# A change to a kernel

A Trainium2 kernel in Tile. Each change is traced through the code before it is run; then its result is given, and at the end why.

## The inputs

From the reference program:

~~~python
kernel_name = 'mk_gnn_resnorm_d2_gnn_r8_10e588'
~~~

The reference program's inputs, by name, type and shape:

~~~text
x: float32 [2500, 256]
src: int32 [82500]
dst: int32 [82500]
edge_type_8: int32 [82500]
edge_weight1: float32 [82500, 1]
L0_gnn_basis: float32 [2, 8, 256, 256]
L0_gnn_coeff: float32 [2, 8, 8]
L0_gnn_bias: float32 [2, 256]
L1_gnn_W_in: float32 [256, 256]
L1_gnn_b_in: float32 [256]
L1_gnn_W_agg: float32 [3, 256, 256]
L1_gnn_W_self: float32 [3, 256, 256]
L1_gnn_b_hid: float32 [3, 256]
L1_gnn_W_out: float32 [256, 256]
L1_gnn_b_out: float32 [256]
~~~

## The kernel

This version passes the check below. Parts that the changes do not touch are left out, as marked.

~~~python
import math
from contextlib import ExitStack
import numpy as np
import concourse.bass as bass
import concourse.tile as tile
from concourse import mybir
from concourse._compat import with_exitstack
F32 = mybir.dt.float32
F16 = mybir.dt.float16
F8 = mybir.dt.float8e4
U8 = mybir.dt.uint8
I32 = mybir.dt.int32
AF = mybir.ActivationFunctionType
OP = mybir.AluOpType
AX = mybir.AxisListType
PSUM = bass.MemoryType.PSUM
DRAM = bass.MemoryType.DRAM
P = 128
N = 2500
E = 82500
D = 256
R = 8
B = 8
EPS = 1e-5
NCH = -(-E // P)
LAST = E - (NCH - 1) * P
NT = -(-N // P)
TRI = [(0, 7), (2, 12), (5, 16)]
QUI = [(0, 7), (2, 12), (5, 16), (9, 20), (12, 25)]
TW, QW = 16, 25
NTRI, NQUI = NCH // 3, NCH // 5
assert NTRI * 3 == NCH and NQUI * 5 == NCH
GT = 8
NG = -(-NTRI // GT)
NKEY = -(-NTRI // 4) * 4
NKEYA = -(-NQUI // 2) * 2
NSL = -(-NCH // 4) * 4
NPAD = N + 28
DB = 512
NDB = -(-N // DB)
SC = 32.0
SW = 256.0
SN = 256.0
MARGIN = 4.8
GA = 15
SA = 6
HA = 10
CA = 4
GAP = 36
LAGA = 34
PARTS = [(0, 6), (6, 12), (12, 16)]
WHOLE, WP = 6.4, 4
BATCH = [(366, 8), (442, 14), (584, 6)]
PICKS = [range(100, 630, 26), [*range(12, 330, 29), *range(345, 600, 42)]]
PICK_ACT = [(), ()]
PSTEP = 1.1
PLEAD = int(NT * PSTEP) + 7
HEAD0 = 90
EARLY_SELF = [(j, o, 448 + 14 * (2 * j + o)) for j in range(3) for o in range(2)] + [(3, 0, 656), (3, 1, 659)]
def rows_of(t):
    return min(P, N - t * P)
def group_tiles():
    mean = E / N
    def dev(e):
        t = e / E
        return MARGIN * math.sqrt((E - N) * t * (1 - t)) + 40
    lo, hi = [], []
    for g in range(NG):
        e0, e1 = g * GT * 3 * P, min((g + 1) * GT * 3 * P, E) - 1
        lo.append(max(0, math.floor((e0 - dev(e0)) / mean) - 1) // P)
        hi.append((min(N, math.ceil((e1 + dev(e1)) / mean) + 2) - 1) // P)
    return lo, hi
TLO, THI = group_tiles()
NB = len(TRI) + len(QUI) + 1
NF = 2 * NT + 2 * NB + 3
def shape_constants():
    g = np.arange(NCH) // (GT * 3)
    crow = np.stack([np.array(TLO)[g] * P, np.array(THI)[g] * P])
    p = np.arange(P)
    ccol = np.concatenate([(p % TW)[:, None], (p[:, None] % 16 == np.arange(16)[None, :])], 1)
    cmax = np.array([b for _, b in TRI] + [b for _, b in QUI] + [P])
    cmin = np.array([a for a, _ in TRI] + [a for a, _ in QUI] + [0])
    return crow.astype(np.float32), ccol.astype(np.float32), np.concatenate([cmin, cmax]).astype(np.float32)
def bcast_rows(ap, n):
    return bass.AP(tensor=ap.tensor, offset=ap.offset, ap=[[0, P], [1, n]])
class Steps:
    def __init__(self):
        self.work = {}
        self.now = -1
    def at(self, step, fn, *args):
        assert step > self.now
        self.work.setdefault(step, []).append((fn, args))
    def soon(self, steps, fn, *args):
        self.work.setdefault(self.now + steps, []).insert(0, (fn, args))
    def run_until(self, step):
        while self.now < step:
            self.now += 1
            for fn, args in self.work.pop(self.now, ()):
                fn(*args)
def layernorm(nc, pool, y, n, eps):
    st = pool.tile([P, nc.vector.BN_STATS_DIM], F32, name="st")
    nc.vector.bn_stats(st[:n], y[:n])
    mv = pool.tile([P, nc.vector.BN_AGGR_DIM], F32, name="mv")
    nc.vector.bn_aggr(mv[:n], st[:n])
    sd = pool.tile([P, 1], F32, name="sd")
    nc.scalar.activation(sd[:n], mv[:n, 1:2], AF.Sqrt, bias=eps[:n])
    nc.vector.reciprocal(sd[:n], sd[:n])
    nc.vector.tensor_scalar(y[:n], y[:n], mv[:n, 0:1], sd[:n], op0=OP.subtract, op1=OP.mult)
def general(ctx, tc, x, srcT, dstT, etT, nrmT, basis, coeff, bias, w_in, b_in, w_agg, w_self, b_hid,
            w_out, b_out, out, x_d, h_d, x1_d):
    nc = tc.nc
    one = ctx.enter_context(tc.tile_pool(name="g_one", bufs=1))
    two = ctx.enter_context(tc.tile_pool(name="g_two", bufs=2))
    ps_s = ctx.enter_context(tc.tile_pool(name="g_ps_s", bufs=1, space=PSUM))
    ps_o = ctx.enter_context(tc.tile_pool(name="g_ps_o", bufs=1, space=PSUM))
    H = NT // 2
    iota = one.tile([P, H * P], F32, name="g_iota")
    nc.gpsimd.iota(iota, pattern=[[1, H * P]], base=0, channel_multiplier=0,
                   allow_small_or_imprecise_dtypes=True)
    iop = one.tile([P, 1], F32, name="g_iop")
    nc.gpsimd.iota(iop, pattern=[[0, 1]], base=0, channel_multiplier=1,
                   allow_small_or_imprecise_dtypes=True)
    ident = one.tile([P, P], F32, name="g_ident")
    nc.vector.tensor_scalar(ident, iota[:, :P], iop, None, op0=OP.is_equal)
    eps = one.tile([P, 1], F32, name="g_eps")
    nc.vector.memset(eps, EPS)
    zero = one.tile([P, 2 * D], F32, name="g_zero")
    nc.vector.memset(zero, 0.0)
    ones = one.tile([P, D], F32, name="g_ones")
    nc.vector.memset(ones, 1.0)
    src = one.tile([P, NCH], I32, name="g_src")
    nc.sync.dma_start(src, srcT)
    rel = one.tile([P, NCH], I32, name="g_rel")
    nc.sync.dma_start(rel, etT)
    dst_i = one.tile([P, NCH], I32, name="g_dsti")
    nc.sync.dma_start(dst_i, dstT)
    nrm = one.tile([P, NCH], F32, name="g_nrm")
    nc.sync.dma_start(nrm, nrmT)
    dst = one.tile([P, NCH], F32, name="g_dst")
    nc.vector.tensor_copy(dst, dst_i)
    srcf = one.tile([P, NCH], F32, name="g_srcf")
    nc.vector.tensor_copy(srcf, src)
    srcr = one.tile([P, NCH], I32, name="g_srcr")
    nc.vector.tensor_scalar(srcr, src, float(R), None, op0=OP.mult)
    nc.vector.tensor_add(rel, srcr, rel)
    W0 = one.tile([P, 2, 2, R, D], F32, name="g_W0")
    cb = one.tile([P, B, 2, R], F32, name="g_cb")
    for b in range(B):
        nc.sync.dma_start(cb[:, b], bcast_rows(coeff[16 * b], 2 * R).rearrange("p (l r) -> p l r", l=2))
    for l in range(2):
        for h in range(2):
            for b in range(B):
                bs = two.tile([P, D], F32, name="g_bs")
                nc.sync.dma_start(bs, basis[l, b, h * P:(h + 1) * P])
                for r in range(R):
# ... lines 156 to 161 left out
    W1 = one.tile([P, len(mats), 2, D], F32, name="g_W1")
# ... lines 163 to 165 left out
    bb = one.tile([P, len(rows), D], F32, name="g_bb")
    for k, m in enumerate(rows):
        nc.sync.dma_start(bb[:, k], bcast_rows(m, D))
    deg = one.tile([P, NT], F32, name="g_deg")
    def transposed(y, n):
        pt = ps_o.tile([P, 2, P], F32, name="g_pt")
        for f in range(2):
            nc.tensor.transpose(pt[:, f, :n], y[:n, f * P:(f + 1) * P], ident[:n, :n])
        yT = two.tile([P, 2, P], F32, name="g_yT")
        nc.vector.tensor_copy(yT[:, :, :n], pt[:, :, :n])
        return yT
    def segment_sum(table, ix, seg, weights, finish):
        for half in range(2):
            acc = ps_s.tile([P, H // 2, 2 * D], F32, name="g_acc")
            for k in range(H // 2):
                nc.tensor.matmul(acc[:, k], zero[:, :P], zero, start=True, stop=False, skip_group_check=True)
            def chunk(c, n):
                m = two.tile([P, 3], F32, name="g_m")
# ... lines 184 to 189 left out
                if table is not None:
                    o = two.tile([P, 1], I32, name="g_o")
                    nc.vector.tensor_copy(o[:n], ix[:n, c])
                    v = two.tile([P, D], F32, name="g_v")
# ... lines 194 to 196 left out
                S = two.tile([P, H, P], F32, name="g_S")
                nc.vector.tensor_scalar(S[:n].rearrange("p a b -> p (a b)"), iota[:n], m[:n, 0:1], m[:n, 1:2],
                                        op0=OP.is_equal, op1=OP.mult)
                for k in range(H):
                    nc.tensor.matmul(acc[:, k // 2, (k % 2) * D:(k % 2 + 1) * D], S[:n, k], v[:n],
                                     start=False, stop=False, skip_group_check=True)
            with tc.For_i(0, NCH - 1, 1) as i:
                chunk(bass.ds(i, 1), P)
# ... lines 205 to 207 left out
    def project(h):
        for t in range(NT):
            n = rows_of(t)
            y = two.tile([P, D], F32, name="g_y")
            nc.sync.dma_start(y[:n], h[t * P:t * P + n])
            yT = transposed(y, n)
            xr = two.tile([P, R, D], F32, name="g_xr")
            for r in range(0, R, 2):
                po = ps_o.tile([P, 2, D], F32, name="g_po")
# ... lines 217 to 221 left out
    def product(ins, n, b):
        po = ps_o.tile([P, D], F32, name="g_pm")
        for k, (yT, m) in enumerate(ins):
            for f in range(2):
                nc.tensor.matmul(po[:n], yT[:, f, :n], W1[:, m, f], start=(k + f == 0),
                                 stop=(k == len(ins) - 1 and f == 1))
        z = two.tile([P, D], F32, name="g_z")
        nc.vector.tensor_add(z[:n], po[:n], bb[:n, b])
        return z
    def end_rel(t, acc):
        n = rows_of(t)
        y = two.tile([P, D], F32, name="g_y")
# ... lines 234 to 238 left out
        xt = two.tile([P, D], F32, name="g_xt")
# ... lines 240 to 248 left out
    def end_degree(t, acc):
        nc.vector.tensor_scalar(deg[:, t:t + 1], acc[:, 0:1], 1.0, None, op0=OP.max)
    segment_sum(None, None, srcf, False, end_degree)
    nc.vector.reciprocal(deg, deg)
    def end_mean(t, acc):
        n = rows_of(t)
        y = two.tile([P, D], F32, name="g_y")
        nc.vector.tensor_scalar(y[:n], acc[:n], deg[:n, t:t + 1], None, op0=OP.mult)
        aT = transposed(y, n)
        xt = two.tile([P, D], F32, name="g_xt")
# ... lines 259 to 266 left out
        xt = two.tile([P, D], F32, name="g_xt")
# ... lines 268 to 271 left out
    for layer in range(3):
        segment_sum(h_d[(layer + 1) % 2], dst_i, srcf, False, end_mean)
@with_exitstack
def gnn_kernel(ctx, tc, x, srcT, dstT, etT, nrmT, dst3, dst5, dst5q, dstk, srcr, crow, ccol, cbnd,
# ... lines 276 to 278 left out
    dram = ctx.enter_context(tc.tile_pool(name="dram", bufs=1, space=DRAM))
    wr_d = dram.tile([2, 2, R, D, D], F16, name="wr_d")
    h1_d = dram.tile([N, D], F32, name="h1_d")
    x1_d = dram.tile([N, D], F32, name="x1_d")
    h2_d = dram.tile([N, D], F32, name="h2_d")
    xr_d = dram.tile([N, R, D], F32, name="xr_d")
    part_d = dram.tile([NDB, 2, P, DB], F32, name="part_d")
    self_d = dram.tile([NDB, 2, P, DB], F32, name="self_d")
    ideg_d = dram.tile([1, N], F32, name="ideg_d")
    xs_d = dram.tile([N, 2 * D], F16, name="xs_d")
    fl = ctx.enter_context(tc.tile_pool(name="fl", bufs=1, side="right"))
    ok = fl.tile([P, NF], F32, name="ok")
    bad = fl.tile([P, 1], I32, name="bad")
# ... lines 292 to 295 left out
    with tc.tile_pool(name="end", bufs=1) as end, tc.tile_pool(name="ps_end", bufs=1, space=PSUM) as ps_end:
        one = end.tile([P, P], F32, name="one")
        nc.vector.memset(one, 1.0)
        s = end.tile([P, 1], F32, name="s")
        nc.vector.reduce_sum(s, ok, axis=AX.X)
        ps = ps_end.tile([P, 1], F32, name="ps")
# ... lines 302 to 308 left out
def fast_path(ctx, tc, x, srcT, dstT, etT, nrmT, dst3, dst5, dst5q, dstk, srcr, crow, ccol, cbnd,
# ... lines 310 to 312 left out
    keep = ctx.enter_context(tc.tile_pool(name="keep", bufs=1, side="right"))
    AT = keep.tile([P, NT, NPAD], F8, name="AT")
    ATu = AT.bitcast(U8)
    ATi = AT.bitcast(I32)
    both = [keep.tile([P, NT, 2, D], F16, name="both%d" % k) for k in range(2)]
    ATz = AT.rearrange("p a b -> p (a b)").bitcast(F32)
    const = ctx.enter_context(tc.tile_pool(name="const", bufs=1))
    l0 = ctx.enter_context(ExitStack())
    edge = l0.enter_context(tc.tile_pool(name="edge", bufs=1))
    idx = edge.tile([P, NCH], I32, name="idx")
    HEAD = 48
    nc.sync.dma_start(idx[:, :HEAD], srcT[:, :HEAD])
    ident = const.tile([P, P], F32, name="ident")
    iota = const.tile([P, P], F32, name="iota")
    nc.gpsimd.iota(iota, pattern=[[1, P]], base=0, channel_multiplier=0,
                   allow_small_or_imprecise_dtypes=True)
    iotah = const.tile([P, P], F16, name="iotah")
    iota4 = const.tile([P, P, 4], F16, name="iota4")
    iop = const.tile([P, 1], F32, name="iop")
    nc.gpsimd.iota(iop, pattern=[[0, 1]], base=0, channel_multiplier=1,
                   allow_small_or_imprecise_dtypes=True)
    nc.scalar.activation(const.tile([P, 1], F32, name="root"), iop, AF.Sqrt)
    nodes = const.tile([P, NT], F32, name="nodes")
    nc.gpsimd.iota(nodes, pattern=[[P, NT]], base=-(N // 2), channel_multiplier=1,
                   allow_small_or_imprecise_dtypes=True)
    minus = const.tile([P, NT], F32, name="minus")
    one_c = const.tile([P, 1], F32, name="one_c")
    ccs = const.tile([P, 17], F32, name="ccs")
    eps = const.tile([P, 1], F32, name="eps")
    ones = const.tile([P, P], F16, name="ones")
    id16 = const.tile([P, P], F16, name="id16")
    sws = const.tile([2, P], F16, name="sws")
    b2 = const.tile([2, 3, D], F16, name="b2")
    gpool = l0.enter_context(tc.tile_pool(name="gpool", bufs=GA + 2))
    cpool = l0.enter_context(tc.tile_pool(name="cpool", bufs=6))
    h4pool = l0.enter_context(tc.tile_pool(name="h4pool", bufs=7))
    apool = l0.enter_context(tc.tile_pool(name="apool", bufs=2))
    rpool = l0.enter_context(tc.tile_pool(name="rpool", bufs=2))
    ps_a = l0.enter_context(tc.tile_pool(name="ps_a", bufs=2, space=PSUM))
    ps_t = l0.enter_context(tc.tile_pool(name="ps_t", bufs=1, space=PSUM))
    ps_acc = l0.enter_context(tc.tile_pool(name="ps_acc", bufs=2, space=PSUM))
    ps_h = l0.enter_context(tc.tile_pool(name="ps_h", bufs=1, space=PSUM))
    hpool = l0.enter_context(tc.tile_pool(name="hpool", bufs=2))
    nrm = edge.tile([P, NCH], F32, name="nrm")
    key = edge.tile([P, 3, NKEY], F16, name="key")
    key32 = edge.tile([P, HEAD0], F32, name="key32")
    bk = edge.tile([P, NG], F32, name="bk")
    W = edge.tile([P, 2, 2, R, D], F16, name="W")
    l01 = ExitStack()
    build = l01.enter_context(tc.tile_pool(name="build", bufs=1))
    spool = l01.enter_context(tc.tile_pool(name="spool", bufs=SA + 5))
    bwork = l01.enter_context(tc.tile_pool(name="bwork", bufs=8))
    ps_b = l01.enter_context(tc.tile_pool(name="ps_b", bufs=2, space=PSUM))
    iota2 = build.tile([P, NT * 13, 2], F16, name="iota2")
    nc.gpsimd.iota(iota2, pattern=[[1, NT * 13], [0, 2]], base=0, channel_multiplier=0,
                   allow_small_or_imprecise_dtypes=True)
    nrml = build.tile([P, NCH], F32, name="nrml")
    sl = build.tile([P, NSL], F16, name="sl")
    keyA = build.tile([P, 5, NKEYA], F16, name="keyA")
    bq = build.tile([1, NQUI], I32, name="bq")
    bmx = build.tile([P, NB], F32, name="bmx")
    bmn = build.tile([P, NB], F32, name="bmn")
    def mode(layer, c):
        if c in picked[layer]:
            return 2
        return layer + 1 if layer or c >= HEAD0 else 0
    assert HEAD0 % 6 == 0 and HEAD0 <= PICKS[0][0]
    gathered, picked = {}, [{c + k for c in PICKS[l] for k in range(2)} for l in range(2)]
    def gather(layer, c, table):
        if c in picked[layer]:
            return
        n = P if c < NCH - 1 else LAST
        g = gpool.tile([P, D], F32, name="g")
        if mode(layer, c) == 1:
            g = g.bitcast(F16)
            table = xs_d
        nc.gpsimd.indirect_dma_start(
            out=g[:n], out_offset=None, in_=table,
            in_offset=bass.IndirectOffsetOnAxis(ap=idx[:n, c:c + 1], axis=0))
        gathered[layer, c] = g
    for c in range(GA):
        gather(0, c, x)
    steps = Steps()
    S1 = NCH + GAP
    prep_ctx = ExitStack()
    prep = prep_ctx.enter_context(tc.tile_pool(name="prep", bufs=1))
    ti = prep.tile([P, NCH], I32, name="ti")
    tj = prep.tile([P, NCH], I32, name="tj")
    tb = prep.tile([P, NCH], I32, name="tb")
    rel3 = prep.tile([P, NCH], F32, name="rel3")
    def keys(c0, c1):
        s = slice(c0, c1)
        nc.sync.dma_start(ti[:, s], dstT[:, s])
        nc.sync.dma_start(tb[:, s], bcast_rows(dst3[c0:c1], c1 - c0))
        nc.sync.dma_start(tj[:, s], etT[:, s])
        nc.sync.dma_start(nrm[:, s], nrmT[:, s])
        if c0:
            nc.sync.dma_start(idx[:, s], srcT[:, s])
    def keys_1(c0, c1):
        s = slice(c0, c1)
        nc.vector.tensor_sub(rel3[:, s], ti[:, s], tb[:, s])
        for j, (a, b) in enumerate(TRI):
            s, k = slice(c0 + j, c1, 3), key[:, j, c0 // 3:c1 // 3]
            nc.vector.tensor_scalar(k, tj[:, s], float(b - a), float(a), op0=OP.mult, op1=OP.subtract)
            nc.vector.tensor_add(k, k, rel3[:, s])
        h = min(c1, HEAD0)
        nc.vector.tensor_copy(key32[:, c0:h].rearrange("p (i j) -> p j i", j=3), key[:, :, c0 // 3:h // 3])
        s = slice(c0, c1)
        nc.vector.tensor_scalar(nrm[:, s], nrm[:, s], SN, None, op0=OP.mult)
    def parts_of_norms():
        hi = tj.bitcast(F16)[:, :NCH]
        nc.vector.tensor_copy(hi, nrm)
        nc.vector.tensor_sub(nrml, nrm, hi)
# ... lines 426 to 436 left out
    cf = prep.tile([P, 2, R], F32, name="cf")
    nc.scalar.dma_start(cf.rearrange("p l r -> p (l r)"), coeff)
    mix = prep.tile([P, 2, R, 16], F32, name="mix")
# ... lines 440 to 442 left out
    def w_load(l, q):
        bs = stage[:, q % 4 * 4 * D:(q % 4 + 1) * 4 * D].bitcast(F32).rearrange("p (k o) -> p k o", k=2)
        nc.sync.dma_start(bs, basis[l].rearrange("b (i k) o -> (b i) k o", k=16)[:, 2 * q:2 * q + 2])
        return bs
    def w_mix(l, q, bs, pool, name):
        wo = stage[:, (16 + q % 2 * 4) * D:(20 + q % 2 * 4) * D].rearrange("p (q k o) -> p q k o", q=2, k=2)
        pw = pool.tile([P, 2, D], F32, name=name)
        nc.tensor.matmul(pw, mix[:, l].rearrange("p r i -> p (r i)"), bs, start=True, stop=True)
        steps.at(steps.now + (1 if l == 0 else 3), lambda: nc.scalar.mul(wo[:, 0], pw, SW))
        def low():
            nc.vector.scalar_tensor_tensor(wo[:, 1], pw, SW, wo[:, 0], op0=OP.mult, op1=OP.subtract)
            nc.sync.dma_start(wr_d[l].rearrange("t r (i k) o -> (r i) t k o", k=16)[:, :, 2 * q:2 * q + 2], wo)
        steps.at(steps.now + (2 if l == 0 else 5), low)
    def load_w(l):
        for t in range(2):
            for h in range(2):
                nc.sync.dma_start(W[:, t, h], wr_d[l, t, :, h * P:(h + 1) * P].rearrange("r p o -> p r o"))
    bss = [w_load(0, q) for q in range(4)]
    keys(HEAD, NCH)
    def w_first(q):
        w_mix(0, q, bss[q], ps_b, "pb")
        if q < 4:
            bss.append(w_load(0, q + 4))
        if q == 7:
            steps.at(steps.now + 3, load_w, 0)
    for q in range(8):
        steps.at(3 + 2 * q, w_first, q)
    tk = prep.tile([P, NG], I32, name="tk")
    br = both[1][0:1, 2:5].rearrange("p t q d -> p (t q d)").bitcast(F32).rearrange("p (k d) -> p k d", k=3)
    bp = both[1][0:1, 5:8].rearrange("p t q d -> p (t q d)").rearrange("p (q k d) -> p q k d", q=2, k=3)
    def biases():
        nc.vector.tensor_scalar(bp[:, 0], br, SC, None, op0=OP.mult)
        nc.vector.scalar_tensor_tensor(bp[:, 1], br, SC, bp[:, 0], op0=OP.mult, op1=OP.subtract)
        for q in range(2):
            nc.sync.dma_start(b2[q:q + 1], bp[:, q])
    def keys_2():
        keys_1(HEAD, NCH)
    def keys_3():
        nc.sync.dma_start(tk, dstk)
        nc.sync.dma_start(tb, bcast_rows(dst5, NCH))
        nc.sync.dma_start(bq, dst5q)
        nc.sync.dma_start(br[:, :2], bias[None])
        nc.sync.dma_start(br[:, 2], b_in[None])
    def keys_4():
        nc.vector.tensor_scalar(tj, idx, 127, None, op0=OP.bitwise_and)
        nc.vector.tensor_copy(sl[:, :NCH], tj)
        nc.vector.tensor_scalar(tj, idx, 7, None, op0=OP.logical_shift_right)
        nc.vector.tensor_sub(rel3, ti, tb)
        for j, (a, b) in enumerate(QUI):
            s, k = slice(j, NCH, 5), keyA[:, j, :NQUI]
            nc.vector.tensor_scalar(k, tj[:, s], float(b - a), float(a), op0=OP.mult, op1=OP.subtract)
            nc.vector.tensor_add(k, k, rel3[:, s])
        nc.vector.tensor_copy(bk, tk)
        nc.vector.tensor_scalar(bk, bk, ccs[:, 0:1], None, op0=OP.add)
    def check_row(row):
        nc.sync.dma_start(tb if row is dst3 else tb.bitcast(F32), bcast_rows(row, NCH))
    def check(k, m, k_max=None, k_min=None):
        for j in range(m):
            v = rel3[:, j:NCH:m]
            if k_max is not False:
                nc.vector.tensor_reduce(bmx[:, k + j:k + j + 1], v, axis=AX.X, op=OP.max)
            if k_min is not False:
                nc.vector.tensor_reduce(bmn[:, k + j:k + j + 1], v, axis=AX.X, op=OP.min)
    def checks(k):
# ... lines 507 to 513 left out
        elif k == 2:
            nc.vector.tensor_sub(rel3, ti, tb.bitcast(F32))
            check(8, 1, k_max=False)
            check_row(crow[1])
        elif k == 3:
            nc.vector.tensor_sub(rel3, ti, tb.bitcast(F32))
            check(8, 1, k_min=False)
            bnd = prep.tile([P, 2 * NB], F32, name="bnd")
            nc.sync.dma_start(bnd, bcast_rows(cbnd, 2 * NB))
            nc.vector.tensor_tensor(ok[:, 2 * NT:2 * NT + NB], bmn, bnd[:, :NB], op=OP.is_ge)
            nc.vector.tensor_tensor(ok[:, 2 * NT + NB:2 * NT + 2 * NB], bmx, bnd[:, NB:], op=OP.is_lt)
    NZ = NT * NPAD // 4
    ZA = 16
    def zero(k):
        n = NZ // ZA
        nc.scalar.memzero(ATz[:, k * n:(k + 1) * n])
# ... lines 530 to 537 left out
    for q in range(8):
        t = 24 * (q // 2 + 4) + 17 + q % 2 * 6
        steps.at(t - 6, lambda q=q: w2.append(w_load(1, q)))
        steps.at(t, lambda q=q: w_mix(1, q, w2[q], ps_t, "pt"))
    for k in range(4):
        steps.at(400 + 8 * k, checks, k)
# ... lines 544 to 548 left out
    def count_hot(c):
        if c % 4 == 0:
            ohs_[c // 4] = ohs = bwork.tile([P, P, 4], F16, name="ohs", bufs=3)
            nc.vector.tensor_tensor(ohs, iota4, sl[:, None, c:c + 4].to_broadcast([P, P, 4]), op=OP.is_equal)
        q, j = divmod(c, 5)
        if q % 2 == 0:
            a, b = QUI[j]
            w = NT * (b - a)
            ohd_[q // 2, j] = ohd = bwork.tile([P, NT * 13, 2], F16, name="ohd")
            nc.vector.tensor_tensor(ohd[:, :w], iota2[:, :w], keyA[:, None, j, q:q + 2].to_broadcast([P, w, 2]),
                                    op=OP.is_equal)
    def count_mm(c):
        n = P if c < NCH - 1 else LAST
        q, j = divmod(c, 5)
        a, b = QUI[j]
        if j == 0:
            pbs[q] = ps_b.tile([P, NT, QW], F32, name="pb")
        nc.tensor.matmul(pbs[q][:, :, a:b], ohs_[c // 4][:n, :, c % 4],
                         ohd_[q // 2, j][:n, :NT * (b - a), q % 2].rearrange("p (s d) -> p s d", s=NT),
                         start=(j == 0), stop=(j == 4), skip_group_check=True)
    def count_add(q):
        v = nc.vector.value_load(bq[0:1, q:q + 1], min_val=0, max_val=N)
        s = ATu[:, :, bass.ds(v, QW)]
        nc.vector.tensor_add(s, s, pbs.pop(q))
    def count_at(c):
        late = c - (NCH - LAGA - 2)
        return c + LAGA if late < 0 else NCH + 20 + late // 2
# ... lines 576 to 582 left out
    def split_x(t):
        n = rows_of(t)
        xs = build.tile([P, D], F32, name="xs", bufs=4)
        nc.sync.dma_start(xs[:n], x[t * P:t * P + n])
        steps.at(steps.now + 3, lambda: nc.scalar.mul(both[0][:n, t, 0], xs[:n], SC))
        def low():
            nc.vector.scalar_tensor_tensor(both[0][:n, t, 1], xs[:n], SC, both[0][:n, t, 0],
                                           op0=OP.mult, op1=OP.subtract)
            nc.sync.dma_start(xs_d[t * P:t * P + n], both[0][:n, t].rearrange("p q d -> p (q d)"))
        steps.at(steps.now + 4, low)
    for t in range(NT):
        steps.at(20 + 2 * t, split_x, t)
    def weighted(layer, c, rows):
        n = P if c < NCH - 1 else LAST
        gathered[layer, c] = g = cpool.tile([P, 2 * D], F16, name="cv")
        nc.scalar.mul(g[:n, :D], rows[:n], nrm[:n, c:c + 1])
        steps.at(steps.now + 1, lambda: nc.vector.scalar_tensor_tensor(
            g[:n, D:], rows[:n], nrm[:n, c:c + 1], g[:n, :D], op0=OP.mult, op1=OP.subtract))
    def pick(layer, c, s):
        st = {}
        def load():
            st["i"] = hpool.tile([P, 2 * P], I32, name="si", bufs=1)
            nc.sync.dma_start(st["i"], bcast_rows(srcr[c * P:(c + 2) * P], 2 * P))
        def shift():
            st["s"] = hpool.tile([P, 2 * P], F16, name="ss")
            nc.vector.tensor_scalar(st["s"], st["i"], float(-(N // 2)), None, op0=OP.add)
        def hot(t):
            n = rows_of(t)
            st[t] = oh = hpool.tile([P, 2 * P], F16, name="oh", bufs=8)
            if t in PICK_ACT[layer]:
                nc.scalar.activation(oh[:n], st["s"][:n], AF.Abs, bias=minus[:n, t:t + 1])
                nc.scalar.activation(oh[:n], oh[:n], AF.Relu, bias=one_c[:n], scale=-1.0 / SN)
            else:
                nc.vector.tensor_scalar(oh[:n], st["s"][:n], nodes[:n, t:t + 1], 1.0 / SN,
                                        op0=OP.is_equal, op1=OP.mult)
        def mm(t):
            n = rows_of(t)
            if t == 0:
                st["p"] = ps_h.tile([P, 2, D], F32, name="ph")
            oh = st.pop(t)
            for k in range(2):
                for q in range(2):
                    nc.tensor.matmul(st["p"][:, k], oh[:n, k * P:(k + 1) * P], both[layer][:n, t, q],
                                     start=(t == k == q == 0), stop=(t == NT - 1 and q == 1), skip_group_check=True)
        def out():
            for k in range(2):
                weighted(layer, c + k, st["p"][:, k])
# ... lines 630 to 632 left out
        for t in range(NT):
            steps.at(s + int(PSTEP * t), hot, t)
            steps.at(s + int(PSTEP * t) + 3, mm, t)
        steps.at(s + PLEAD - 3, out)
    for c in PICKS[0]:
        pick(0, c, c)
    for c in PICKS[1]:
        pick(1, c, S1 + c)
    tiles_of, first_group, last_group = [], {}, {}
# ... lines 642 to 646 left out
    def l0_layer(layer, s0, table, finalize):
        acc, agg, H_, S_, psA_ = {}, {}, {}, {}, {}
        def hot(i, j):
            w = R * (TRI[j][1] - TRI[j][0])
            H_[i, j] = H = h4pool.tile([P, R * 11, 4], F16, name="H")
            nc.vector.tensor_tensor(H[:, :w], iota4[:, :w], key[:, None, j, 4 * i:4 * i + 4].to_broadcast([P, w, 4]),
                                    op=OP.is_equal)
        def weigh(c):
# ... lines 655 to 657 left out
            if m == 0:
                S_[c] = S = spool.tile([P, R * 11], F32, name="S")
# ... lines 660 to 663 left out
            H = H_[k // 4, j][:n, :w, k % 4]
# ... lines 665 to 667 left out
            S = spool.tile([P, R * 11], F32, name="S").bitcast(F16).rearrange("p (q k) -> p q k", q=2)
# ... lines 669 to 674 left out
        def convert(c):
            weighted(layer, c, gathered[layer, c])
        def scatter(c):
# ... lines 678 to 681 left out
            if k % GT == 0 and j == 0:
                agg[g] = apool.tile([P, 2, 2 * R, P], F16, name="agg")
            if bt == 0 and j == 0:
                psA_[bank] = ps_a.tile([P, 2 * R, 2 * TW], F32, name="psA")
            G, S = gathered.pop((layer, c)), S_.pop(c)
            if mode(layer, c) == 0:
                pairs = [(G[:n], S[0])]
            else:
                G = [G[:n, :D], G[:n, D:]]
# ... lines 691 to 697 left out
            if j == 2 and (bt == 1 or k == NTRI - 1):
# ... lines 699 to 701 left out
                scale = 1.0 if layer else 1.0 / SN if c >= HEAD0 else SC / SN
                steps.soon(2, lambda: nc.scalar.mul(hi, ps, scale))
                steps.at(steps.now + 4, lambda: nc.vector.scalar_tensor_tensor(
                    lo, ps, scale, hi, op0=OP.mult, op1=OP.subtract))
        def transform(g, part, m, st):
            if part == 0:
                st["pt"] = ps_t.tile([P, D], F32, name="pt")
            for i in range(part * 2, part * 2 + 2):
                for q, t in ((0, 0), (0, 1), (1, 0)):
                    nc.tensor.matmul(st["pt"][:m], agg[g][:, q, i, :m], W[:, t, i // R, i % R],
                                     start=(i == 0 and q == t), stop=(i == 2 * R - 1 and q == 1))
            if part == 7:
                agg.pop(g)
        def select(g, m, st):
            for t in tiles_of[g]:
                st[t] = sel = rpool.tile([P, P], F16, name="sel", bufs=3)
                nc.vector.tensor_scalar(sel[:m], iotah[:m], bk[:m, g:g + 1], -float(P * t),
                                        op0=OP.subtract, op1=OP.is_equal)
        def rows(g, m, st):
            st["rows"] = r = rpool.tile([P, 2, D], F16, name="rows")
            nc.scalar.mul(r[:m, 0], st["pt"][:m], 1.0 / SW)
            steps.at(steps.now + 1, lambda: nc.vector.scalar_tensor_tensor(
                r[:m, 1], st["pt"][:m], 1.0 / SW, r[:m, 0], op0=OP.mult, op1=OP.subtract))
        def begin(g):
            for t in tiles_of[g]:
                if g == first_group[t]:
                    acc[t] = ps_acc.tile([P, D], F32, name="acc")
                    nc.tensor.matmul(acc[t], ones[:2], b2[:, layer], start=True, stop=False)
        def spread(g, m, st):
            for t in tiles_of[g]:
                for q in range(2):
                    nc.tensor.matmul(acc[t], st[t][:m], st["rows"][:m, q], start=False,
                                     stop=(g == last_group[t] and q == 1))
        for c in range(NCH):
# ... lines 736 to 762 left out
        def start():
            for j in range(3):
                hot(0, j)
            for c in range(SA):
                weigh(c)
        return start, end
    def finish_1(s, t, acc):
        n = rows_of(t)
        def a():
            h = rpool.tile([P, D], F32, name="rows")
            if t % 2 or t < NT - 2:
                nc.scalar.activation(h[:n], acc.pop(t)[:n], AF.Relu, scale=1.0 / SN)
            else:
                nc.vector.tensor_scalar(h[:n], acc.pop(t)[:n], 0.0, 1.0 / SN, op0=OP.max, op1=OP.mult)
            nc.sync.dma_start(h1_d[t * P:t * P + n], h[:n])
            steps.at(steps.now + 1, lambda: nc.scalar.mul(both[1][:n, t, 0], h[:n], SN))
            steps.at(steps.now + 2, lambda: nc.vector.scalar_tensor_tensor(
                both[1][:n, t, 1], h[:n], SN, both[1][:n, t, 0], op0=OP.mult, op1=OP.subtract))
        steps.at(s, a)
# ... lines 782 to 787 left out
    bh = const.tile([P, 3, 2], F32, name="bh")
    hT = both[0].rearrange("p t q d -> p (t q d)").rearrange("p (q f n) -> p q f n", q=2, f=2)
    Wm = both[1].rearrange("p t q d -> p (t q d)")[:, :6 * 4 * D].rearrange("p (m q f d) -> p m q f d", m=6, q=2, f=2)
    def weights(k):
        return Wm[:, k - 1] if k else env["W0"]
    matrices = (w_self[0], w_agg[0], w_self[1], w_agg[1], w_self[2], w_agg[2], w_out)
    l02 = ExitStack()
    env = {}
    def open_2():
        l01.close()
        hp = ctx.enter_context(tc.tile_pool(name="hp", bufs=1, side="right"))
        hl[0] = hp.tile([P, NT, 2, D], F16, name="hl0")
        env["W0"] = hp.tile([P, 2, 2, D], F16, name="W0")
        env["one"] = l02.enter_context(tc.tile_pool(name="l02a", bufs=1))
        env["work"] = l02.enter_context(tc.tile_pool(name="work", bufs=2))
        env["ps_m"] = l02.enter_context(tc.tile_pool(name="ps_m", bufs=1, space=PSUM))
        env["ps_p"] = l02.enter_context(tc.tile_pool(name="ps_p", bufs=1, space=PSUM))
        env["Win"] = env["one"].tile([P, 2, 2, D], F16, name="Win")
        split_w(w_in, env["Win"])
        env["bo"] = bo_bc = env["one"].tile([P, D], F32, name="bo_bc")
        nc.sync.dma_start(bo_bc, bcast_rows(b_out, D))
    def layernorm(pool, y, n, okc, low):
        st = pool.tile([P, nc.vector.BN_STATS_DIM], F32, name="st")
        nc.vector.bn_stats(st[:n], y[:n])
        mv = pool.tile([P, nc.vector.BN_AGGR_DIM], F32, name="mv")
        nc.vector.bn_aggr(mv[:n], st[:n])
        sd = pool.tile([P, 1], F32, name="sd")
        nc.vector.tensor_scalar(ok[:n, okc:okc + 1], mv[:n, 1:2], 2.0 ** -10 if low else 1e30, None,
                                op0=OP.is_gt if low else OP.is_lt)
        def root():
            nc.scalar.activation(sd[:n], mv[:n, 1:2], AF.Sqrt, bias=eps[:n])
        def rest():
            nc.vector.reciprocal(sd[:n], sd[:n])
            nc.vector.tensor_scalar(y[:n], y[:n], mv[:n, 0:1], sd[:n], op0=OP.subtract, op1=OP.mult)
        return root, rest
    def finish_2(s, t, acc):
        n = rows_of(t)
        d0 = t * P
        st = {}
        def fetch():
            st["x"] = xt = env["work"].tile([P, D], F32, name="xt")
            nc.sync.dma_start(xt[:n], x[d0:d0 + n])
        def a():
            work = env["work"]
            st["y"] = y = work.tile([P, D], F32, name="y")
            nc.vector.scalar_tensor_tensor(y[:n], acc.pop(t)[:n], 1.0 / SC, st["x"][:n], op0=OP.mult, op1=OP.add)
            st["ln"] = layernorm(work, y, n, t, True)
        def a2():
            st["ln"][0]()
        def b():
            st["ln"][1]()
        def c():
            st["pT"] = pT = env["ps_m"].tile([P, 2, P], F32, name="pm")
            for f in range(2):
                nc.tensor.transpose(pT[:, f, :n], st["y"][:n, f * P:(f + 1) * P], ident[:n, :n])
        def d():
            st["xT"] = xT = env["work"].tile([P, 2, 2, P], F16, name="xT")
            nc.scalar.mul(xT[:, 0, :, :n], st["pT"][:, :, :n], SC)
        def d2():
            nc.vector.scalar_tensor_tensor(st["xT"][:, 1, :, :n], st["pT"][:, :, :n], SC, st["xT"][:, 0, :, :n],
                                           op0=OP.mult, op1=OP.subtract)
        def e():
            st["ph"] = ph = env["ps_m"].tile([P, D], F32, name="pm")
            nc.tensor.matmul(ph[:n], sws[:, :n], b2[:, 2], start=True, stop=False)
            for f in range(2):
                for q, t in ((0, 0), (0, 1), (1, 0)):
                    nc.tensor.matmul(ph[:n], st["xT"][:, q, f, :n], env["Win"][:, t, f], start=False,
                                     stop=(f == 1 and q == 1))
        def f():
            nc.scalar.mul(hl[0][:n, t, 0], st["ph"][:n], 1.0 / SW)
        def g():
            nc.vector.scalar_tensor_tensor(hl[0][:n, t, 1], st["ph"][:n], 1.0 / SW, hl[0][:n, t, 0],
                                           op0=OP.mult, op1=OP.subtract)
        def turn():
            st["px"] = px = env["ps_m"].tile([P, 2, 2, P], F16, name="pm")
            for q in range(2):
                for f in range(2):
                    nc.tensor.transpose(px[:, q, f, :n], hl[0][:n, t, q, f * P:(f + 1) * P], id16[:n, :n])
        def turned():
            nc.scalar.copy(hT[:, :, :, d0:d0 + n], st["px"][:, :, :, :n])
        def end():
            nc.vector.tensor_add(st["y"][:n], st["y"][:n], env["bo"][:n])
            nc.sync.dma_start(x1_d[d0:d0 + n], st["y"][:n])
        for (t0, t1), (start, _) in zip(PARTS, BATCH):
            assert not t0 <= t < t1 or s + 13 < S1 + start, (t, s + 13 - S1)
        steps.at(s - 3, fetch)
        for k, fn in zip((0, 2, 3, 6, 7, 8, 9, 11, 12, 13, 14, 15), (a, a2, b, c, d, d2, e, f, g, end, turn, turned)):
            steps.at(s + k, fn)
        for j, _, start in EARLY_SELF:
            assert t // 4 != j or s + 15 < S1 + start, (t, s + 15 - S1)
        return s + 15
    def flip(i, j0):
        js = range(j0, min(j0 + 2, NT))
        ni, nj = rows_of(i), min(2 * P, N - j0 * P)
        px = env["ps_p"].tile([P, 2, 2, P], F32, name="pp")
        for k, j in enumerate(js):
            n = rows_of(j)
            nc.tensor.matmul(px[:n, 0, k, :ni], AT[:ni, i, j * P:j * P + n], id16[:ni, :ni], start=True, stop=True)
            if j != i:
                nc.tensor.matmul(px[:ni, 1, k, :n], AT[:n, j, i * P:i * P + ni], id16[:n, :n], start=True, stop=True)
        steps.soon(1, flipped, i, j0, px)
    def flipped(i, j0, px):
        ni, nj = rows_of(i), min(2 * P, N - j0 * P)
        full = nj // P
        if full:
            nc.scalar.copy(AT[:, j0:j0 + full, i * P:i * P + ni], px[:, 0, :full, :ni], saturate=False)
        if nj % P:
            n = nj % P
            nc.scalar.copy(AT[:n, j0 + full, i * P:i * P + ni], px[:n, 0, full, :ni], saturate=False)
        o = P if i == j0 else 0
        if nj > o:
            nc.scalar.copy(AT[:ni, i, j0 * P + o:j0 * P + nj],
                           px[:ni, 1].rearrange("p k n -> p (k n)")[:, o:nj], saturate=False)
    def whole(i, k):
        n = NPAD // WP
        u = ATi[:, i, k * n // 4:(k + 1) * n // 4]
        if i == k == 0:
            env["bits"] = env["one"].tile([P, n // 4], I32, name="bits")
            env["deg"] = env["one"].tile([P, NT, WP], F32, name="deg")
            nc.vector.tensor_copy(env["bits"], u)
        else:
            nc.vector.tensor_tensor(env["bits"], env["bits"], u, op=OP.bitwise_or)
        nc.scalar.activation(AT[:, i, k * n:(k + 1) * n], ATu[:, i, k * n:(k + 1) * n], AF.Copy,
                             accum_out=env["deg"][:, i, k:k + 1], saturate=False)
    def degrees():
        bits, one = env["bits"], env["one"]
        mn, mx = [one.tile([P, 1], F32, name=n) for n in ("mn", "mx")]
        dg = one.tile([P, NT], F32, name="dg")
        def store():
            full = N // P
            with nc.allow_non_contiguous_dma(reason="one number per node"):
                nc.sync.dma_start(ideg_d[0, :full * P].rearrange("(t p) -> p t", p=P), dg[:, :full])
                nc.sync.dma_start(ideg_d[0, full * P:].rearrange("(t p) -> p t", t=1), dg[:N % P, full:])
        for k, fn in enumerate((
                lambda: nc.vector.tensor_scalar(bits, bits, 0xF0F0F0F0 - (1 << 32), None, op0=OP.bitwise_and),
                lambda: nc.vector.tensor_scalar(bits, bits, 0, None, op0=OP.is_equal),
                lambda: nc.vector.tensor_reduce(mn, bits, axis=AX.X, op=OP.min),
                lambda: nc.vector.tensor_copy(ok[:, NF - 1:], mn),
                lambda: nc.vector.reduce_sum(dg, env["deg"], axis=AX.X),
                lambda: nc.vector.reduce_sum(ok[:, NF - 2:NF - 1], dg, axis=AX.X),
                lambda: nc.vector.tensor_scalar(dg, dg, 1.0, None, op0=OP.max),
                lambda: nc.vector.tensor_reduce(mx, dg, axis=AX.X, op=OP.max),
                lambda: nc.vector.tensor_scalar(ok[:, NF - 3:NF - 2], mx, 2048.0, None, op0=OP.is_lt),
                lambda: nc.vector.reciprocal(dg, dg), store)):
            steps.at(steps.now + 2 + k, fn)
    def early(b, u):
        j, h = divmod(u, 2)
        d0, w = j * DB, min(DB, N - j * DB)
        t0, t1 = PARTS[b]
        st = {}
        def mm(ts, first, last):
            if first:
                st["p"] = env["ps_p"].tile([P, DB], F32, name="pp")
                if b:
                    st["old"] = env["work"].tile([P, DB], F32, name="old")
                    nc.sync.dma_start(st["old"][:, :w], part_d[j, h, :, :w])
            for t in ts:
                for q in range(2):
                    nc.tensor.matmul(st["p"][:, :w], hl[0][:, t, q, h * P:(h + 1) * P], AT[:, t, d0:d0 + w],
                                     start=(t == t0 and q == 0), stop=(t == t1 - 1 and q == 1))
        def fin():
            new = st["old"] if b else env["work"].tile([P, DB], F32, name="old")
            if b:
                nc.vector.tensor_add(new[:, :w], st["p"][:, :w], new[:, :w])
            else:
                nc.vector.tensor_copy(new[:, :w], st["p"][:, :w])
            nc.sync.dma_start(part_d[j, h, :, :w], new[:, :w])
        s, gap = BATCH[b]
        s += S1 + u * gap
        half = (t0 + t1) // 2
        steps.at(s, mm, range(t0, half), True, False)
        steps.at(s + 1, mm, range(half, t1), False, True)
        steps.at(s + 3, fin)
    def weigh_part(pw, w, mat, mov, o, first, last):
        k = 0
        for f in range(2):
            for a, b in ((0, 0), (0, 1), (1, 0)):
                nc.tensor.matmul(pw[:, :w], mat[:, a, f, o * P:(o + 1) * P], mov[:, b, f],
                                 start=(first and k == 0), stop=(last and k == 5))
                k += 1
    def early_self(j, o):
        pw = env["ps_p"].tile([P, DB], F32, name="pp")
        weigh_part(pw, DB, weights(0), hT[:, :, :, j * DB:(j + 1) * DB], o, True, True)
        def out():
            sf = env["work"].tile([P, DB], F32, name="old")
            nc.vector.tensor_copy(sf, pw)
            nc.sync.dma_start(self_d[j, o], sf)
        steps.at(steps.now + 2, out)
    for j, o, start in EARLY_SELF:
        steps.at(S1 + start, early_self, j, o)
    steps.at(count_at(NCH - 1) + 9, open_2)
    def split_w(m, dst):
        wt = env["work"].tile([P, 2 * D], F32, name="old").rearrange("p (h o) -> p h o", h=2)
        nc.sync.dma_start(wt, m.rearrange("(h p) o -> p h o", p=P))
        steps.at(steps.now + 4, lambda: nc.scalar.mul(dst[:, 0], wt, SW))
        steps.at(steps.now + 6, lambda: nc.vector.scalar_tensor_tensor(
            dst[:, 1], wt, SW, dst[:, 0], op0=OP.mult, op1=OP.subtract))
    def scale_bias():
        with nc.allow_non_contiguous_dma(reason="bias vectors by partition"):
            nc.sync.dma_start(bh, b_hid.rearrange("l (h p) -> p l h", p=P))
        nc.vector.tensor_scalar(bh, bh, SC, None, op0=OP.mult)
    steps.at(S1 + 42, scale_bias)
    steps.at(S1 + 430, lambda: split_w(matrices[0], weights(0)))
    assert PICKS[1][-1] < 612
    steps.at(S1 + 612, split_w, matrices[1], weights(1))
    s = S1 + 16
    for i in range(NT):
        for k in range(WP):
            steps.at(s + int(WHOLE * (i + k / WP)), whole, i, k)
    s += int(WHOLE * NT)
    steps.at(s, degrees)
    for i in range(NT):
        for j0 in range(i, NT, 2):
            steps.at(s, flip, i, j0)
            s += 2
    assert s <= S1 + BATCH[0][0]
    for b in range(len(PARTS)):
        for u in range(2 * NDB):
            early(b, u)
    load_w(1)
    for c in range(GA):
        gather(1, c, h1_d)
    start, end2 = l0_layer(1, S1, h1_d, finish_2)
    start()
    steps.run_until(max(end2, max(steps.work)))
    l02.close()
    l0.close()
    lp = ctx.enter_context(tc.tile_pool(name="lp", bufs=1))
    lw = ctx.enter_context(tc.tile_pool(name="lw", bufs=2))
    ps_g = ctx.enter_context(tc.tile_pool(name="ps_g", bufs=2, space=PSUM))
    ps_w = ctx.enter_context(tc.tile_pool(name="ps_w", bufs=2, space=PSUM))
    ps_x = ctx.enter_context(tc.tile_pool(name="ps_x", bufs=2, space=PSUM))
    hl[1] = lp.tile([P, NT, 2, D], F16, name="hl1")
    def split_rest(k):
        dst = weights(k)
        wt = lw.tile([P, 2 * D], F32, name="tmp", bufs=5).rearrange("p (h o) -> p h o", h=2)
        nc.sync.dma_start(wt, matrices[k].rearrange("(h p) o -> p h o", p=P))
        nc.scalar.mul(dst[:, 0], wt, SW)
        nc.vector.scalar_tensor_tensor(dst[:, 1], wt, SW, dst[:, 0], op0=OP.mult, op1=OP.subtract)
    class Block:
        def __init__(self, l, d0, w):
            self.l, self.d0, self.w = l, d0, w
            self.first = PARTS[-1][1] if l == 0 else 0
            self.tiles = range(d0 // P, -(-(d0 + w) // P))
        def fetch(self):
            w, d0 = self.w, self.d0
            self.idg = lw.tile([P, DB], F32, name="idg")
            nc.sync.dma_start(self.idg[:, :w], bcast_rows(ideg_d[0, d0:d0 + w], w))
            self.old = []
            if self.l == 0:
                for h in range(2):
                    old = lw.tile([P, DB], F32, name="tmp", bufs=5)
                    nc.sync.dma_start(old[:, :w], part_d[d0 // DB, h, :, :w])
                    self.old.append(old)
            self.selfs = []
            if self.l == 0 and w == DB:
                for o in range(2):
                    sf = lw.tile([P, DB], F32, name="sf", bufs=4)
                    nc.sync.dma_start(sf, self_d[d0 // DB, o])
                    self.selfs.append(sf)
            self.x1 = {}
        def fetch_x1(self):
            if self.l == 2:
                for t in self.tiles:
                    n = rows_of(t)
                    self.x1[t] = xr = lw.tile([P, DB], F32, name="tmp", bufs=5)[:, :D]
                    nc.sync.dma_start(xr[:n], x1_d[t * P:t * P + n])
        def aggregate(self, ss):
            if ss[0] == self.first:
                self.pg = ps_g.tile([P, 2, DB], F32, name="pg")
            for s in ss:
                k = rows_of(s)
                for h in range(2):
                    for q in range(2):
                        nc.tensor.matmul(self.pg[:, h, :self.w], hl[self.l % 2][:k, s, q, h * P:(h + 1) * P],
                                         AT[:k, s, self.d0:self.d0 + self.w],
                                         start=(s == self.first and q == 0), stop=(s == NT - 1 and q == 1))
        def mean(self):
            w = self.w
            self.agh = lw.tile([P, 2, 2, DB], F16, name="agh")
            ags = []
            for h in range(2):
                ags.append(lw.tile([P, DB], F32, name="ag"))
                ag = ags[h][:, :w]
                if self.old:
                    nc.vector.tensor_add(ag, self.pg[:, h, :w], self.old[h][:, :w])
                    nc.vector.tensor_mul(ag, ag, self.idg[:, :w])
                else:
                    nc.vector.tensor_mul(ag, self.pg[:, h, :w], self.idg[:, :w])
                nc.scalar.copy(self.agh[:, 0, h, :w], ag)
            for h in range(2):
                nc.vector.tensor_sub(self.agh[:, 1, h, :w], ags[h][:, :w], self.agh[:, 0, h, :w])
        def weigh(self, o):
            l, w, s = self.l, self.w, slice(self.d0, self.d0 + self.w)
            pw = ps_w.tile([P, DB], F32, name="pw")
            early = bool(self.selfs)
            if not early:
                weigh_part(pw, w, weights(2 * l), hT[:, :, :, s], o, True, False)
            weigh_part(pw, w, weights(2 * l + 1), self.agh[:, :, :, :w], o, early, True)
            h32 = lw.tile([P, DB], F32, name="h32")
            if early:
                nc.vector.tensor_add(h32, pw, self.selfs[o])
            nc.scalar.activation(h32[:, :w], (h32 if early else pw)[:, :w], AF.Relu, bias=bh[:, l, o:o + 1],
                                 scale=1.0 / SW)
            self.h32 = getattr(self, "h32", []) + [h32]
        def store_h(self):
            w, s = self.w, slice(self.d0, self.d0 + self.w)
            for o in range(2):
                nc.scalar.copy(hT[:, 0, o, s], self.h32[o][:, :w])
                nc.vector.tensor_sub(hT[:, 1, o, s], self.h32[o][:, :w], hT[:, 0, o, s])
        def turn(self, t):
            n = rows_of(t)
            if self.l < 2:
                px = ps_x.tile([P, 2, 2, P], F16, name="px")
# ... lines 1102 to 1107 left out
            px = ps_x.tile([P, D], F32, name="px")
# ... lines 1109 to 1115 left out
            nc.vector.scalar_tensor_tensor(xr[:n], px[:n], 1.0 / (SC * SW), xr[:n], op0=OP.mult, op1=OP.add)
            for fn in layernorm(lw, xr, n, NT + t, False):
                fn()
            nc.sync.dma_start(out[t * P:t * P + n], xr[:n])
# ... lines 1120 to 1122 left out
    def weigh_0(bl):
        bl.fetch_x1()
        bl.weigh(0)
    def weigh_1(bl):
        bl.weigh(1)
        bl.store_h()
    def follow(bl):
        return [lambda: weigh_0(bl), lambda: weigh_1(bl)] + [lambda t=t: bl.turn(t) for t in bl.tiles]
    first = blocks[:NDB]
    for j, bl in enumerate(first):
# ... lines 1133 to 1143 left out
    after = {14: [2, 2, 1, 1, 1, 1, 2, 2, 2, 0], 6: [0, 1, 1, 0, 1, 1, 1, 1, 0, 0]}
# ... lines 1145 to 1161 left out
_INS = ['L0_gnn_basis', 'L0_gnn_coeff', 'L0_gnn_bias', 'L1_gnn_W_in', 'L1_gnn_b_in', 'L1_gnn_W_agg',
        'L1_gnn_W_self', 'L1_gnn_b_hid', 'L1_gnn_W_out', 'L1_gnn_b_out']
def kernel(**inputs):
# ... lines 1165 to 1167 left out
    from concourse.bass_utils import run_bass_kernel_spmd as _run
    nc = _bacc.Bacc("TRN2", target_bir_lowering=False, num_devices=1)
    arrays, args = {}, []
    def give(name, a):
        a = np.ascontiguousarray(a)
        arrays[f"in_{name}_dram"] = a
        args.append(nc.dram_tensor(f"in_{name}_dram", a.shape, _mybir.dt.from_np(a.dtype), kind="ExternalInput").ap())
    def columns(name, fill):
        a = np.asarray(inputs[name]).reshape(E)
        if fill:
            a = np.concatenate([a, np.repeat(a[-1:], NCH * P - E)])
        else:
            a = np.pad(a, (0, NCH * P - E))
        return a.reshape(NCH, P)
    give("x", inputs["x"])
    dst = columns("dst", True)
    give("src", columns("src", False).T)
    give("dst", dst.T)
    give("edge_type_8", columns("edge_type_8", False).T)
    give("edge_weight1", columns("edge_weight1", False).T)
    first = dst[:, 0]
    give("dst3", np.repeat(first[::3], 3))
    give("dst5", np.repeat(first[::5], 5))
    give("dst5q", first[::5][None])
    src_rows = columns("src", False).reshape(-1)
    tri = np.concatenate([first[::3], np.repeat(first[-1:], NG * GT - NTRI)])
    give("dstk", np.repeat(tri.reshape(NG, GT), TW, axis=1).T)
# ... lines 1195 to 1202 left out
    o = nc.dram_tensor("out_0_dram", (N, D), F32, kind="ExternalOutput").ap()
# ... lines 1204 to 1208 left out
~~~

## The check

Each version is built for the chip and then run in the instruction-level simulator with its race detector on. The run must end, and the outputs must be finite and agree with the reference within bounds. A version can fail by a data race, a semaphore race, a deadlock, NaN or inf, wrong values, a read of memory that it has not written, or a refusal by the build. The simulator fills memory that was never written with NaN and refuses most reads of bytes that still belong to an earlier tile. Tile gives a tile its slot at its first write; tiles of one tag take their slots in the order in which the code first writes them, while other ready work may be reordered; a deadlock over slots is found when the kernel is built.

## Change 1, to the kernel above

~~~diff
--- before.py
+++ after.py
@@ -49,9 +49,9 @@
 GAP = 36
 LAGA = 34
 PARTS = [(0, 6), (6, 12), (12, 16)]
-WHOLE, WP = 6.4, 4
+WHOLE, WP = 6.2, 4
 BATCH = [(366, 8), (442, 14), (584, 6)]
-PICKS = [range(100, 630, 26), [*range(12, 330, 29), *range(345, 600, 42)]]
+PICKS = [range(100, 630, 25), [*range(8, 340, 25), *range(345, 620, 38)]]
 PICK_ACT = [(), ()]
 PSTEP = 1.1
 PLEAD = int(NT * PSTEP) + 7
@@ -907,8 +907,9 @@
             nc.vector.tensor_copy(env["bits"], u)
         else:
             nc.vector.tensor_tensor(env["bits"], env["bits"], u, op=OP.bitwise_or)
-        nc.scalar.activation(AT[:, i, k * n:(k + 1) * n], ATu[:, i, k * n:(k + 1) * n], AF.Copy,
-                             accum_out=env["deg"][:, i, k:k + 1], saturate=False)
+        steps.at(steps.now + 3, lambda: nc.scalar.activation(
+            AT[:, i, k * n:(k + 1) * n], ATu[:, i, k * n:(k + 1) * n], AF.Copy,
+            accum_out=env["deg"][:, i, k:k + 1], saturate=False))
     def degrees():
         bits, one = env["bits"], env["one"]
         mn, mx = [one.tile([P, 1], F32, name=n) for n in ("mn", "mx")]
@@ -994,7 +995,7 @@
     for i in range(NT):
         for k in range(WP):
             steps.at(s + int(WHOLE * (i + k / WP)), whole, i, k)
-    s += int(WHOLE * NT)
+    s += int(WHOLE * NT) + 3
     steps.at(s, degrees)
     for i in range(NT):
         for j0 in range(i, NT, 2):
~~~

### Trace

1. Hunks in order.
 - `WHOLE` goes from 6.4 to 6.2: the steps of `whole`, which touch `AT`, `bits` and `deg`.
 - `PICKS`: other chunks and spacings; tags `si` (1), `ss` (2), `oh` (8), PSUM `ph` (1), and `cv` through `weighted`.
 - `whole`: the ACT conversion of `AT` with `accum_out` moves 3 steps later.
 - `s += int(WHOLE * NT) + 3`: moves `degrees` and the flips.

2. Constants: NCH = 645, NT = 20, S1 = 681, PLEAD = 22 + 7 = 29. `whole` runs at S1+16+int(6.2*(i+k/4)). The first trip is at S1+16 with its ACT at +19, and (10,0) runs at +78 with its ACT at +81. The last, (19,3), gives int(122.45) = 122, so +138 with its ACT at +141. `degrees` and the first flip come at 16+124+3 = +143, after every conversion.

3. Does the delayed lambda see changed variables? `i`, `k` and `n` are locals of one `whole` call and are never rebound. `env["deg"]` is created in the (0,0) call, before any lambda runs. The OR into `bits` reads the U8 counts of its own slice at the earlier step, and the in-place FP8 write follows in program order, so Tile orders the pair. The first `reduce_sum` of `deg` comes at +143+2+4 = +149.

4. Flips: the sum of ceil((20-i)/2) is 110, at 2 steps each, 220. Then s = 143+220 = 363, and `assert s <= S1 + BATCH[0][0]` compares 363 with 366. It holds.

5. `PICKS[0]` is 100, 125, ..., 625. A pick at s has its matmuls from s+3 to s+int(20.9)+3 = s+23, and `out` at s+26 with the DVE half at s+27. The next pick 25 later first writes `ph` at s+28. The single `ph` slot is read out by then, for the first pair (100, 125) and for the last (600, 625).

6. `PICKS[1]`: `range(8, 340, 25)` is 8, 33, ..., 308, 333, then `range(345, 620, 38)` is 345, 383, ..., 611. `assert PICKS[1][-1] < 612` holds. Pick 611 reads `both[1]` tile 0 at 585 and tile 1 at 586; `split_w` into `weights(1)` starts at 612 and writes at 616, after those reads.

7. The start at 8 instead of 12 makes the reads of `both[1]` earlier: t=19 is read at S1+8-29+23 = S1+2 rather than +6. Whether `finish_1` has written tile 19 by then depends on the left-out schedule in `l0_layer`; not decided here.

8. At the seam the spacing is 345-333 = 12, where the old lists had 302 then 345, spacing 43. Can two picks be open at once on one `ph`? Relative to S1, pick 333 first writes `ph` at 307, its last matmul is at 327 and its `out` at 330/331. Pick 345 first writes its own `ph` at 319. That matmul needs the slot, which is freed only after `out` of pick 333.

9. Could the scheduler get past this by running pick 333's later matmuls first? They are ready work if their `oh` tiles exist, so `ph` alone need not lock. Now `oh`, with 8 slots, first written in code order. Pick 345 writes t=0..7 at 316+int(1.1t): 316, 317, 318, 319, 320, 321, 322, 323. Each is released only by its `mm(t)`, and all of these write the blocked `ph`. Pick 333 writes t=18 at 304+19 = 323 and t=19 at 304+20 = 324.

10. So eight `oh` tiles of pick 345 precede `oh` t=19 of pick 333 in the tag's order. Once pick 333's earlier tiles drain, those eight fill every slot. Tile t=19 of pick 333 then waits for a matmul of pick 345, which waits for `ph`, which waits for `out` of pick 333, which needs its matmul of t=19. The cycle closes, and freedom to reorder other work does not break it, since the order within the tag is fixed. The left-out lines of `pick` lie before the loop that issues `hot` and `mm`, and `out` follows it; the spacing of their printed steps decides this.

11. Weighing: the delayed conversion and the asserts hold. The slot cycle between `ph` and `oh` exists on every schedule and is found at build time, ahead of anything the simulator could see, including the open question of step 7. The forecast is a deadlock over slots at picks 333 and 345 of layer 1.

Verdict before the run: it deadlocks (chance of passing: 4 in 100).

### Result

The version deadlocked.

~~~text
DeadlockException: Deadlock detected!
Tile ph_23840 (needed by I-23841, InstMatmult from kernel.py::625) is waiting for a slot of tag 'ph' (without tag= or offset=, a tile's tag is its name) of pool 'ps_h' (bufs=1); all of that tag's slots are held by ph_23540.
Tile oh_23886 (needed by I-23887, InstTensorScalarPtr from kernel.py::616) is waiting for a slot of tag 'oh' (without tag= or offset=, a tile's tag is its name) of pool 'hpool' (bufs=8); all of that tag's slots are held by oh_23761, oh_23777, oh_23779, oh_23811, oh_23813, oh_23838, oh_23845, oh_23880.
Tile g_24107 (needed by I-24110, InstDMACopy from kernel.py::389) is waiting for a slot of tag 'g' (without tag= or offset=, a tile's tag is its name) of pool 'gpool' (bufs=17); all of that tag's slots are held by g_23572, g_23598, g_23618, g_23640, g_23663, g_23691, g_23709, g_23741, g_23763, g_23786, g_23888, g_23921, g_23953, g_23986, g_24019, g_24053, g_24076.
If the tiles on a line above must be live at the same time, raise bufs= for their tag or give some of them another tag.
  line 1205, in kernel: with _tile.TileContext(nc) as tc:
~~~

## Trying a fix

Steps 8 to 10 found this. `ph_23540` belongs to pick 333 and `ph_23840` to pick 345; `oh_23886` is the `oh` tile shut out of the eight slots, and the `g` line follows. The repair must separate the two ranges: ending the first at 308 leaves 37 steps.

~~~diff
--- before.py
+++ after.py
@@ -52,5 +52,5 @@
 WHOLE, WP = 6.2, 4
 BATCH = [(366, 8), (442, 14), (584, 6)]
-PICKS = [range(100, 630, 25), [*range(8, 340, 25), *range(345, 620, 38)]]
+PICKS = [range(100, 630, 25), [*range(8, 320, 25), *range(345, 620, 38)]]
 PICK_ACT = [(), ()]
 PSTEP = 1.1
~~~

Pick 308 has its last `out` work at 306 and pick 345 first writes `ph` at 319, so they never share the slot. Every other spacing is at least 25, against 28 to the next `ph` write and 27 to the last read. Chunks 333 and 334 return to `gather`. The risk left is the early start at 8, where step 7 rests on unprinted lines, and slot orders of other tags that the deadlock hid. Chance of passing: 85 in 100.

The patched version passed the check.

The run confirms that the seam was the fault and that nothing behind it fails the check; it was not run on a chip. The patch cures the fault. It gives up pick 333, so chunks 333 and 334 are gathered again, and keeps the rest of the change. No hunk was tested alone. "Steps 8 to 10 found this" is too wide: step 8 holds, but step 10 likely names the wrong holders and the wrong waiting `oh` tile.

## Why change 1 failed

The deciding rule comes from the code and the message: a tag with `bufs=1` has one slot, held until its tile's last reader, so the next pick may first write `ph` only after `out` and its DVE half at s+27.

The order of the ids, read with the step order, shows a shorter lock than step 10 gives. The eight held `oh` tiles are likely pick 345's t=0..3 and pick 333's t=12..15, and the waiting one pick 345's t=4, at step 320. The matmul that opens `ph` for pick 345 is traced at 319, and pick 333's matmuls from t=12 on are traced from 320. They had likely not been issued behind the blocked one, so pick 333's `ph` was never released. The wait for `g` is likely a consequence.

Before the change the seam was 43 steps, from 302 to 345, and the other spacings were at least 26. The new spacing of 25 still leaves `ph` free for the write at s+28.

On a chip. The build stops while the instructions are being ordered, so no program exists and nothing reaches a chip.

The trace in hindsight. The forecast was right. Step 8 decided it: 333 and 345 are open at once on one `ph`.

Step 10 is false in "those eight fill every slot": likely four of the held tiles are pick 345's and four are pick 333's. Its "Tile t=19 of pick 333 then waits" is likely false too, since the waiting tile is likely pick 345's t=4. Its "Once pick 333's earlier tiles drain" likely did not happen, as t=12 is likely still held. That also tells against step 9's "so `ph` alone need not lock": the `oh` tile of t=12 likely existed and its matmul still did not run ahead of the blocked one. The "slot cycle between `ph` and `oh`" of step 11 is therefore likely not what closed the lock: `ph` was likely already stuck, and the full `oh` slots followed from that.

Step 7 rested on left-out lines. The patched version keeps the start at 8 and passed, so the earlier reads of `both[1]` do not fail the check.

To carry over. When pick start lists are retuned, check every neighbouring gap, the seam between two joined ranges included, against the span from the first write of a `bufs=1` tile to its last read.
